# A change to a kernel

A Trainium2 kernel in Tile. Each change is traced through the code before it is run; then its result is given, and at the end why.

## The inputs

The reference program's inputs, by name, type and shape:

~~~text
L0_attn_x: float32 [4, 2048, 256]
L0_attn_w_qkv: float32 [768, 256]
L0_attn_w_out: float32 [256, 256]
L0_ffn_w_router: float32 [8, 256]
L0_ffn_w_gate: float32 [512, 256]
L0_ffn_w_down: float32 [8, 256, 512]
L0_c: float32 [4, 256]
L0_wmod: float32 [256, 1536]
~~~

## The kernel

This version passes the check below.

~~~python
import math
from contextlib import ExitStack
import concourse.bass as bass
import concourse.tile as tile
from concourse import mybir
from concourse.masks import make_block_diagonal, make_identity, make_upper_triangular
from concourse._compat import with_exitstack
F32 = mybir.dt.float32
AF = mybir.ActivationFunctionType
ALU = mybir.AluOpType
AX = mybir.AxisListType
P = 128
NB, L, D = 4, 2048, 256
DH = 16
NE = 8
HID = 512
N = NB * L
CAP = math.ceil(N / NE * 1.25)
G = 512
NT = G // P
GPB = L // G
NH = D // P
HPH = P // DH
NF = HID // P
LN_EPS = 1e-5
DEN_EPS = 1e-6
GATE_EPS = 1e-6
I32 = mybir.dt.int32
SLOTS = NE * CAP
O_GB, O_CW, O_TOK, W = D, 2 * D, 2 * D + NE, 2 * D + NE + 4
FAR = 65536.0
TPE = CAP // P
BLOCKS = [(i, min(4, TPE - i)) for i in range(0, TPE, 4)]
@with_exitstack
def adaln_block(ctx: ExitStack, tc, x, wqkvT, woutT, wrT, wgT, wdT, cT, wmod, out):
    nc = tc.nc
    PSUM = bass.MemoryType.PSUM
    const = ctx.enter_context(tc.tile_pool(name="const", bufs=1))
    ps = ctx.enter_context(tc.tile_pool(name="ps", bufs=2, space=PSUM))
    tokens = ctx.enter_context(ExitStack())
    xpool = tokens.enter_context(tc.tile_pool(name="xpool", bufs=4))
    def bank(name):
        return ps.tile([P, 512], F32, tag="bank", name=name)
    xg = x.rearrange("(g j p) d -> g p j d", p=P, j=NT)
    og = out.rearrange("(g j p) d -> g p j d", p=P, j=NT)
    xs = {}
    def load_x(g):
        xs[g] = xpool.tile([P, NT, D], F32, tag="x", name=f"x_{g}")
        nc.sync.dma_start(xs[g], xg[g])
    ident = const.tile([P, P], F32, name="ident")
    make_identity(nc, ident)
    tri = const.tile([P, P], F32, name="tri")
    make_upper_triangular(nc, tri, 1.0, diag=True)
    bd = const.tile([P, P], F32, name="bd")
    make_block_diagonal(nc, bd, DH)
    ones = const.tile([P, P], F32, name="ones")
    nc.gpsimd.memset(ones, 1.0)
    ones_g = const.tile([P, G], F32, name="ones_g")
    nc.gpsimd.memset(ones_g, 1.0)
    hsel = const.tile([P, HPH], F32, name="hsel")
    nc.gpsimd.memset(hsel, 1.0)
    nc.gpsimd.affine_select(
        out=hsel, in_=hsel, compare_op=ALU.is_ge, fill=0.0, base=0,
        pattern=[[-DH, HPH]], channel_multiplier=1,
    )
    nc.gpsimd.affine_select(
        out=hsel, in_=hsel, compare_op=ALU.is_ge, fill=0.0, base=DH - 1,
        pattern=[[DH, HPH]], channel_multiplier=-1,
    )
    par = const.tile([P, 2], F32, name="par")
    for q in range(2):
        nc.vector.tensor_reduce(par[:, q : q + 1], hsel[:, q::2], AX.X, ALU.add)
    tri8 = const.tile([P, NE, NE], F32, name="tri8")
    nc.gpsimd.memset(tri8, 1.0)
    nc.gpsimd.affine_select(
        out=tri8, in_=tri8, compare_op=ALU.is_gt, fill=0.0, base=0,
        pattern=[[1, NE], [-1, NE]], channel_multiplier=0,
    )
    hpick = const.tile([P, NH, 32], F32, name="hpick")
    nc.gpsimd.memset(hpick, 0.0)
    for h in range(NH):
        nc.gpsimd.tensor_copy(hpick[:, h, h * HPH : (h + 1) * HPH], hsel)
    spread = const.tile([P, NT, NH * HPH, DH], F32, name="spread")
    nc.gpsimd.memset(spread, 1.0)
    for j in range(NT):
        for s in (1, -1):
            nc.gpsimd.affine_select(
                out=spread[:, j], in_=spread[:, j], compare_op=ALU.is_ge, fill=0.0, base=-32 * j * s,
                pattern=[[-s, NH * HPH], [0, DH]], channel_multiplier=s,
            )
    mhalf = const.tile([P, NT], F32, name="mhalf")
    nc.gpsimd.memset(mhalf, -0.5)
    vpads = []
    for i in range(2):
        vp = const.tile([P, NT, D // 32, 3, DH], F32, name=f"vpad{i}")
        nc.vector.memset(vp, 0.0)
        vpads.append(vp)
    slots = tc.dram_tile([SLOTS, W], F32, name="slots")
    free = const.tile([P, W], F32, name="free")
    nc.gpsimd.memset(free, 0.0)
    nc.gpsimd.memset(free[:, O_TOK : O_TOK + 1], FAR)
    tok0 = const.tile([P, NT], F32, name="tok0")
    nc.gpsimd.iota(tok0, pattern=[[P, NT]], base=0, channel_multiplier=1, allow_small_or_imprecise_dtypes=True)
    eoff = const.tile([P, NE], F32, name="eoff")
    nc.gpsimd.iota(eoff, pattern=[[CAP, NE]], base=-1, channel_multiplier=0, allow_small_or_imprecise_dtypes=True)
    wqkv_sb = const.tile([P, NH, 3 * D], F32, name="wqkv_sb")
    wout_sb = const.tile([P, NH, D], F32, name="wout_sb")
    wr_sb = const.tile([P, NH, NE], F32, name="wr_sb")
    wg_sb = const.tile([P, NH, HID], F32, name="wg_sb")
    wr32 = const.tile([P, NH, 32], F32, name="wr32")
    nc.gpsimd.memset(wr32, 0.0)
    modc = const.tile([P, 4, NH, NB], F32, name="modc")
    gab = const.tile([P, NB, 2, D], F32, name="gab")
    scb = const.tile([P, NB, 2, D], F32, name="scb")
    with tc.tile_pool(name="setup", bufs=1) as sp:
        c_sb = sp.tile([P, NH, NB], F32, name="c_sb")
        wmod_sb = sp.tile([P, NH, 6 * D], F32, name="wmod_sb")
        nc.scalar.dma_start(c_sb, cT.rearrange("(k p) b -> p k b", p=P))
        nc.scalar.dma_start(wmod_sb, wmod.rearrange("(k p) m -> p k m", p=P))
        load_x(0)
        nc.scalar.dma_start(wqkv_sb, wqkvT.rearrange("(k p) m -> p k m", p=P))
        nc.scalar.dma_start(wout_sb, woutT.rearrange("(k p) m -> p k m", p=P))
        nc.scalar.dma_start(wr_sb, wrT.rearrange("(k p) m -> p k m", p=P))
        nc.scalar.dma_start(wg_sb, wgT.rearrange("(k p) m -> p k m", p=P))
        load_x(1)
        th = sp.tile([P, NH, NB], F32, name="th_c")
        nc.scalar.activation(th, c_sb, AF.Tanh, scale=0.5)
        sc = sp.tile([P, NH, NB], F32, name="sc")
        nc.vector.scalar_tensor_tensor(sc, th, 1.0, c_sb, ALU.add, ALU.mult)
        nc.vector.tensor_scalar(sc, sc, 0.5, None, ALU.mult)
        sc_rep = sp.tile([P, NH * NB, P], F32, name="sc_rep")
        nc.vector.tensor_copy(
            sc_rep, sc.rearrange("p k b -> p (k b)").unsqueeze(2).to_broadcast([P, NH * NB, P])
        )
        pc = bank("pc")
        for i, m in enumerate((0, 1, 3, 4)):
            for h in range(NH):
                o = (i * NH + h) * NB
                for k in range(NH):
                    nc.tensor.matmul(
                        pc[:, o : o + NB],
                        wmod_sb[:, k, m * D + h * P : m * D + (h + 1) * P],
                        sc[:, k, :],
                        start=(k == 0),
                        stop=(k == NH - 1),
                    )
        nc.vector.tensor_copy(modc.rearrange("p a h b -> p (a h b)"), pc[:, : 4 * NH * NB])
        nc.vector.tensor_scalar(modc[:, 1::2], modc[:, 1::2], 1.0, None, ALU.add)
        nc.gpsimd.tensor_copy(wr32[:, :, :NE], wr_sb)
        for b in range(NB):
            pg = bank(f"pg_{b}")
            for i, m in enumerate((2, 5)):
                for k in range(NH):
                    nc.tensor.matmul(
                        pg[:, i * D : (i + 1) * D],
                        sc_rep[:, k * NB + b, :],
                        wmod_sb[:, k, m * D : (m + 1) * D],
                        start=(k == 0),
                        stop=(k == NH - 1),
                    )
            sgn = sp.tile([P, 2 * D], F32, tag="sgn", name=f"sgn_{b}")
            nc.vector.tensor_scalar(sgn, pg, 0.0, 2.0, ALU.is_ge, ALU.mult)
            neg = sp.tile([P, 2 * D], F32, tag="neg", name=f"neg_{b}")
            nc.vector.tensor_scalar(neg, pg, -1.0, 0.25, ALU.mult, ALU.max)
            nc.vector.tensor_tensor(neg, neg, pg, ALU.max)
            nc.vector.scalar_tensor_tensor(
                gab[:, b].rearrange("p a d -> p (a d)"), sgn, -1.0, neg, ALU.add, ALU.mult
            )
            pg = bank(f"pg2_{b}")
            for i, m in enumerate((3, 4)):
                for k in range(NH):
                    nc.tensor.matmul(
                        pg[:, i * D : (i + 1) * D],
                        sc_rep[:, k * NB + b, :],
                        wmod_sb[:, k, m * D : (m + 1) * D],
                        start=(k == 0),
                        stop=(k == NH - 1),
                    )
            nc.vector.tensor_copy(scb[:, b, 0, :], pg[:, :D])
            nc.vector.tensor_scalar(scb[:, b, 1, :], pg[:, D:], 1.0, None, ALU.add)
    ps_sc = tokens.enter_context(tc.tile_pool(name="ps_sc", bufs=1, space=PSUM))
    ps_o = tokens.enter_context(tc.tile_pool(name="ps_o", bufs=1, space=PSUM))
    ps_st = tokens.enter_context(tc.tile_pool(name="ps_st", bufs=1, space=PSUM))
    w1 = tokens.enter_context(tc.tile_pool(name="w1", bufs=1))
    w2 = tokens.enter_context(tc.tile_pool(name="w2", bufs=2))
    w4 = tokens.enter_context(tc.tile_pool(name="w4", bufs=4))
    small = tokens.enter_context(tc.tile_pool(name="small", bufs=2))
    hrows = []
    for i in range(2):
        hr = w1.tile([P, NT, W], F32, name=f"hrow{i}")
        nc.gpsimd.memset(hr[:, :, O_TOK:], 0.0)
        hrows.append(hr)
    def after(later, earlier):
        for e in earlier:
            tc.add_manual_dep(
                later.ins, e.ins.name, mybir.DependencyInfo(mybir.DependencyClass.Sync, mybir.DependencyReason.DATA),
                reason="rows in DRAM",
            )
    def apart(inst, group):
        tc.declare_no_dep(inst.ins, group=group, query=mybir.DependencyQuery.ANY_SYNC, reason="different rows")
        tc.add_to_no_dep_group(group, inst.ins)
    G_ = {}
    def normalise(g, which, src):
        n = f"{which}_{g}"
        st = small.tile([P, NT, 6], F32, tag="st", name=f"st{n}")
        mv = small.tile([P, NT, 2], F32, tag="mv", name=f"mv{n}")
        for j in range(NT):
            nc.vector.bn_stats(st[:, j, :], src[:, j, :])
        for j in range(NT):
            nc.vector.bn_aggr(mv[:, j, :], st[:, j, :])
        ve = small.tile([P, NT], F32, tag="ve", name=f"ve{n}")
        nc.vector.tensor_scalar(ve, mv[:, :, 1], LN_EPS, None, ALU.add)
        rstd = small.tile([P, NT], F32, tag="rstd", name=f"rstd{n}")
        nc.gpsimd.tensor_tensor(rstd, ve, mhalf, ALU.pow)
        nmr = small.tile([P, NT], F32, tag="nmr", name=f"nmr{n}")
        nc.vector.scalar_tensor_tensor(nmr, mv[:, :, 0], -1.0, rstd, ALU.mult, ALU.mult)
        xn = w1.tile([P, NT, D], F32, tag=f"xn{which}", name=f"xn{n}")
        for j in range(NT):
            nc.scalar.activation(
                xn[:, j, :], src[:, j, :], AF.Identity, bias=nmr[:, j : j + 1], scale=rstd[:, j : j + 1]
            )
        G_[f"xn{which}", g] = xn
    def to_features(g, which, m):
        b = g // GPB
        xn = G_.pop((f"xn{which}", g))
        hT = w1.tile([P, NH, G], F32, tag=f"hT{which}", name=f"hT{which}_{g}")
        for h in range(NH):
            pt = bank(f"pt{which}_{g}_{h}")
            for j in range(NT):
                nc.tensor.transpose(pt[:, j * P : (j + 1) * P], xn[:, j, h * P : (h + 1) * P], ident)
            nc.scalar.activation(
                hT[:, h, :], pt, AF.Identity,
                bias=modc[:, m, h, b : b + 1], scale=modc[:, m + 1, h, b : b + 1],
            )
        G_[f"hT{which}", g] = hT
    def project(g, name, h, o, bufs):
        if h == 0:
            G_[name, g] = w2.tile([P, NH, G], F32, tag=name, name=f"{name}_{g}", bufs=bufs)
        hT, dst = G_["hTa", g], G_[name, g]
        pq = bank(f"p{name}_{g}_{h}")
        for k in range(NH):
            nc.tensor.matmul(
                pq, wqkv_sb[:, k, o + h * P : o + (h + 1) * P], hT[:, k, :], start=(k == 0), stop=(k == NH - 1)
            )
        ex = w2.tile([P, G], F32, tag="ex", name=f"ex{name}_{g}_{h}")
        nc.scalar.activation(ex, pq, AF.Exp)
        re = w2.tile([P, G], F32, tag="re", name=f"re{name}_{g}_{h}")
        nc.scalar.activation(re, pq, AF.Relu)
        nc.vector.scalar_tensor_tensor(dst[:, h, :], ex, 1.0, re, ALU.min, ALU.add)
    def values(g, j):
        hT, vp = G_["hTa", g], vpads[g % 2]
        pv = bank(f"pv_{g}_{j}")
        for i in range(2):
            for k in range(NH):
                nc.tensor.matmul(
                    pv[:, i * D : (i + 1) * D],
                    hT[:, k, (j + i) * P : (j + i + 1) * P],
                    wqkv_sb[:, k, 2 * D : 3 * D],
                    start=(k == 0),
                    stop=(k == NH - 1),
                )
        for i in range(2):
            nc.scalar.copy(
                vp[:, j + i, :, 0::2, :],
                pv[:, i * D : (i + 1) * D].rearrange("p (a q e) -> p a q e", q=2, e=DH),
            )
    def keys_by_token(g):
        kT = G_["k", g]
        kk = G_["kk", g] = w2.tile([P, NT, NH, P], F32, tag="kk", name=f"kk_{g}")
        for j in range(0, NT, 2):
            pk = bank(f"pk_{g}_{j}")
            for i in range(2):
                for h in range(NH):
                    nc.tensor.transpose(
                        pk[:, (i * NH + h) * P : (i * NH + h + 1) * P],
                        kT[:, h, (j + i) * P : (j + i + 1) * P],
                        ident,
                    )
            nc.scalar.copy(kk[:, j : j + 2].rearrange("p j h s -> p (j h s)"), pk)
    def running_keys(g):
        kT, qT = G_["k", g], G_["q", g]
        zc = w2.tile([P, NH, G], F32, tag="zc", name=f"zc_{g}")
        zq = w1.tile([P, NH, G], F32, tag="zq", name=f"zq_{g}")
        for h in range(NH):
            nc.vector.tensor_tensor_scan(
                zc[:, h, :], ones_g, kT[:, h, :],
                0.0 if g % GPB == 0 else G_["zc", g - 1][:, h, G - 1 : G],
                ALU.mult, ALU.add,
            )
            nc.gpsimd.tensor_tensor(zq[:, h, :], zc[:, h, :], qT[:, h, :], ALU.mult)
        G_["zc", g], G_["zq", g] = zc, zq
        G_.pop(("zc", g - 1), None)
    def denominators(g):
        zq = G_.pop(("zq", g))
        pd = bank(f"pd_{g}")
        for h in range(NH):
            for j in range(NT):
                nc.tensor.matmul(
                    pd[32 * j : 32 * j + 32, :P], hpick[:, h, :], zq[:, h, j * P : (j + 1) * P],
                    start=(h == 0), stop=(h == NH - 1),
                )
        den = small.tile([P, P], F32, tag="den", name=f"den_{g}")
        nc.vector.tensor_scalar(den, pd[:, :P], DEN_EPS, None, ALU.max)
        rden = small.tile([P, P], F32, tag="rden", name=f"rden_{g}")
        nc.vector.reciprocal(rden, den)
        G_["rden", g] = rden
    def scaled_q(g):
        rden, qT = G_.pop(("rden", g)), G_.pop(("q", g))
        qs = w2.tile([P, NH, G], F32, tag="qs", name=f"qs_{g}")
        qeo = w2.tile([P, NH, 2, G], F32, tag="qeo", name=f"qeo_{g}")
        for h in range(NH):
            pr = bank(f"pr_{g}_{h}")
            for j in range(NT):
                nc.tensor.matmul(
                    pr[:, j * P : (j + 1) * P],
                    spread[:, j, h * HPH : (h + 1) * HPH, :].rearrange("p a e -> p (a e)"), rden,
                    start=True, stop=True,
                )
            nc.vector.tensor_tensor(qs[:, h, :], qT[:, h, :], pr, ALU.mult)
            for q in range(2):
                nc.scalar.activation(qeo[:, h, q, :], qs[:, h, :], AF.Copy, scale=par[:, q : q + 1])
        G_["qs", g], G_["qeo", g] = qs, qeo
    def scores(g, j):
        kT, qeo = G_["k", g], G_["qeo", g]
        cols = slice(j * P, (j + 1) * P)
        psc = ps_sc.tile([P, 4, NH, 2, P], F32, tag="psc", name=f"psc_{g}_{j}")
        for h in range(NH):
            for a in range(4):
                r = 32 * a
                nc.tensor.matmul(
                    psc[:, a, h], kT[r : r + 32, h, cols], qeo[r : r + 32, h, :, cols],
                    start=True, stop=True,
                )
        for m in range(2):
            at = w4.tile([P, 2 * NH * 2, P], F32, tag="at", name=f"at_{g}_{j}_{m}")
            nc.vector.tensor_tensor(
                at,
                psc[:, 2 * m : 2 * m + 2].rearrange("p i h q t -> p (i h q) t"),
                tri.unsqueeze(1).to_broadcast([P, 2 * NH * 2, P]),
                ALU.mult,
            )
            G_["at", g, j, m] = at.rearrange("p (i h q) t -> p i h q t", i=2, h=NH)
    def keep_state(g, j):
        if g % GPB == 0 and j == 0:
            G_["s_acc"] = w1.tile([P, NH, P], F32, tag="s_acc", name=f"s_acc_{g}")
        pst, vp, s_acc = ps_st.tile([P, 512], F32, tag="pst", name=f"pst_{g}_{j}"), vpads[g % 2], G_["s_acc"]
        for h in range(NH):
            nc.tensor.matmul(
                pst[:, h * P : (h + 1) * P], G_["kk", g][:, j, h, :], vp[:, j, h * 4 : h * 4 + 4, 0::2, :],
                start=True, stop=True,
            )
        flat = s_acc.rearrange("p h e -> p (h e)")
        if g % GPB == 0 and j == 0:
            nc.vector.tensor_copy(flat, pst[:, : NH * P])
        else:
            nc.vector.tensor_tensor(flat, flat, pst[:, : NH * P], ALU.add)
        s_msk = w2.tile([P, NH, P], F32, tag="s_msk", name=f"s_msk_{g}_{j}")
        nc.gpsimd.tensor_tensor(s_msk, s_acc, bd.unsqueeze(1).to_broadcast([P, NH, P]), ALU.mult)
        G_["s_new"] = s_msk
    def from_state(g, j):
        po = G_["po", g, j] = ps_o.tile([P, 512], F32, tag="po", name=f"po_{g}_{j}")
        if g % GPB == 0 and j == 0:
            return
        for h in range(NH):
            nc.tensor.matmul(
                po[:, h * P : (h + 1) * P], G_["s_old"][:, h, :], G_["qs", g][:, h, j * P : (j + 1) * P],
                start=(h == 0), stop=False,
            )
    def attend(g, j):
        po, vp = G_.pop(("po", g, j)), vpads[g % 2]
        att = [G_.pop(("at", g, j, m)) for m in range(2)]
        first = g % GPB == 0 and j == 0
        for h in range(NH):
            for q in range(2):
                for a in range(4):
                    nc.tensor.matmul(
                        po[32 * a : 32 * a + 32, h * P : (h + 1) * P],
                        vp[:, j, h * 4 + a, q : q + 2, :],
                        att[a // 2][:, a % 2, h, q, :],
                        start=(first and q == 0),
                        stop=(q == 1 and (first or h == NH - 1)),
                    )
        oT = w2.tile([P, NH, P], F32, tag="oT", name=f"oT_{g}_{j}")
        nc.scalar.copy(oT.rearrange("p h t -> p (h t)"), po[:, : NH * P])
        G_["oT", g, j] = oT
    def project_out(g, j):
        b = g // GPB
        if g % GPB == 0 and j == 0:
            wob = G_["wob"] = w1.tile([P, NH, D], F32, tag="wob", name=f"wob_{g}")
            for h in range(NH):
                nc.gpsimd.tensor_tensor(wob[:, h, :], wout_sb[:, h, :], gab[:, b, 0, :], ALU.mult)
        oT, xt = G_.pop(("oT", g, j)), xs[g]
        pw = bank(f"pw_{g}_{j}")
        for h in range(NH):
            nc.tensor.matmul(pw[:, :D], oT[:, h, :], G_["wob"][:, h, :], start=(h == 0), stop=(h == NH - 1))
        nc.vector.tensor_tensor(xt[:, j, :], xt[:, j, :], pw[:, :D], ALU.add)
    inits, to_slots, added = [], [], []
    def second_norm(g):
        b = g // GPB
        xt = xs.pop(g)
        added.append(nc.sync.dma_start(og[g], xt))
        hr = hrows[g % 2]
        if g % GPB < 2:
            nc.gpsimd.tensor_copy(
                hr[:, :, O_GB : O_GB + D], gab[:, b, 1, :].unsqueeze(1).to_broadcast([P, NT, D])
            )
        nc.gpsimd.tensor_scalar(hr[:, :, O_TOK], tok0, float(g * G), None, ALU.add)
        normalise(g, "m", xt)
        xn, h2 = G_["xnm", g], hr[:, :, :D]
        nc.gpsimd.tensor_tensor(h2, xn, scb[:, b, 1, :].unsqueeze(1).to_broadcast([P, NT, D]), ALU.mult)
        nc.gpsimd.tensor_tensor(h2, h2, scb[:, b, 0, :].unsqueeze(1).to_broadcast([P, NT, D]), ALU.add)
    def logits(g):
        hT = G_.pop(("hTm", g))
        pl = bank(f"pl_{g}")
        for k in range(NH):
            for j in range(NT):
                nc.tensor.matmul(
                    pl[32 * j : 32 * j + 32, :P], wr32[:, k, :], hT[:, k, j * P : (j + 1) * P],
                    start=(k == 0), stop=(k == NH - 1),
                )
        lgT = small.tile([P, P], F32, tag="lgT", name=f"lgT_{g}")
        nc.scalar.copy(lgT, pl[:, :P])
        G_["lgT", g] = lgT
    state = {}
    def ranks(g):
        lt = bank(f"lt_{g}")
        nc.tensor.transpose(lt[:, :P], G_.pop(("lgT", g)), ident)
        lg = lt[:, :P].rearrange("p (j e) -> p j e", j=NT)[:, :, :NE]
        def wide(t):
            return t.unsqueeze(2).to_broadcast([P, NT, NE])
        mx = small.tile([P, NT], F32, tag="mx", name=f"mx_{g}")
        nc.vector.tensor_reduce(mx, lg, AX.X, ALU.max)
        gt_ = small.tile([P, NT, NE], F32, tag="gates", name=f"gates_{g}")
        nc.vector.tensor_tensor(gt_, lg, wide(mx), ALU.subtract)
        nc.scalar.activation(gt_, gt_, AF.Exp)
        sm = small.tile([P, NT], F32, tag="sm", name=f"sm_{g}")
        nc.vector.tensor_reduce(sm, gt_, AX.X, ALU.add)
        nc.vector.reciprocal(sm, sm)
        nc.vector.tensor_tensor(gt_, gt_, wide(sm), ALU.mult)
        shape = [P, NT, NE, NE]
        other = gt_.unsqueeze(2).to_broadcast(shape)
        own = gt_.unsqueeze(3).to_broadcast(shape)
        ahead = small.tile(shape, F32, tag="ahead", name=f"ahead_{g}")
        nc.vector.tensor_tensor(ahead, other, own, ALU.is_gt)
        tie = small.tile(shape, F32, tag="tie", name=f"tie_{g}")
        nc.vector.tensor_tensor(tie, other, own, ALU.is_equal)
        nc.vector.tensor_tensor(tie, tie, tri8.unsqueeze(1).to_broadcast(shape), ALU.mult)
        nc.vector.tensor_tensor(ahead, ahead, tie, ALU.add)
        mask = small.tile([P, NT, NE], F32, tag="mask", name=f"mask_{g}")
        rank = small.tile([P, NT, NE], F32, tag="rank", name=f"rank_{g}")
        nc.vector.tensor_reduce(rank, ahead, AX.X, ALU.add)
        nc.vector.tensor_scalar(mask, rank, 1.5, None, ALU.is_lt)
        cnt = small.tile([P, NT + 1, NE], F32, tag="cnt", name=f"cnt_{g}")
        if g == 0:
            nc.gpsimd.memset(cnt[:, 0, :], 0.0)
        else:
            nc.gpsimd.tensor_copy(cnt[:, 0, :], state["cnt"][:, NT, :])
        for j in range(NT):
            nc.gpsimd.tensor_tensor(cnt[:, j + 1, :], cnt[:, j, :], mask[:, j, :], ALU.add)
        state["cnt"] = cnt
        G_["route", g] = gt_, mask, rank, cnt
    def dispatch(g):
        gt_, mask, rank, cnt = G_.pop(("route", g))
        hr = hrows[g % 2]
        def wide(t):
            return t.unsqueeze(2).to_broadcast([P, NT, NE])
        pp = bank(f"pp_{g}")
        nc.tensor.matmul(
            pp[:, : NT * NE], tri, mask.rearrange("p j e -> p (j e)"), start=True, stop=False
        )
        nc.tensor.matmul(
            pp[:, : NT * NE], ones, cnt[:, :NT, :].rearrange("p j e -> p (j e)"), start=False, stop=True
        )
        flat = gt_.rearrange("p j e -> p (j e)")
        slot = small.tile([P, NT, NE], F32, tag="slot", name=f"slot_{g}")
        sflat = slot.rearrange("p j e -> p (j e)")
        nc.vector.tensor_scalar(sflat, pp[:, : NT * NE], float(CAP) + 0.5, FAR, ALU.is_gt, ALU.mult)
        nc.vector.tensor_tensor(sflat, sflat, pp[:, : NT * NE], ALU.add)
        nc.vector.tensor_tensor(slot, slot, eoff.unsqueeze(1).to_broadcast([P, NT, NE]), ALU.add)
        keep = small.tile([P, NT, NE], F32, tag="keep", name=f"keep_{g}")
        kflat = keep.rearrange("p j e -> p (j e)")
        nc.vector.scalar_tensor_tensor(
            kflat, pp[:, : NT * NE], float(CAP) + 0.5, mask.rearrange("p j e -> p (j e)"), ALU.is_lt, ALU.mult
        )
        nc.vector.tensor_tensor(flat, flat, kflat, ALU.mult)
        s2 = small.tile([P, NT], F32, tag="s2", name=f"s2_{g}")
        nc.vector.tensor_reduce(s2, gt_, AX.X, ALU.add)
        nc.vector.tensor_scalar(s2, s2, GATE_EPS, None, ALU.add)
        nc.vector.reciprocal(s2, s2)
        nc.vector.scalar_tensor_tensor(
            hr[:, :, O_CW : O_CW + NE], gt_, 0.5, wide(s2), ALU.mult, ALU.mult
        )
        idx = small.tile([P, 2, NT], I32, tag="idx", name=f"idx_{g}")
        sel = small.tile([P, NT, NE], F32, tag="sel", name=f"sel_{g}")
        own_slot = small.tile([P, 2, NT], F32, tag="own_slot", name=f"own_slot_{g}")
        for c in range(2):
            nc.vector.scalar_tensor_tensor(sel, rank, float(c), slot, ALU.is_equal, ALU.mult)
            nc.vector.tensor_reduce(own_slot[:, c, :], sel, AX.X, ALU.add)
        nc.vector.tensor_copy(idx, own_slot)
        for i in range(g * NT, min((g + 1) * NT, TPE)):
            for e in range(NE):
                at = e * CAP + i * P
                init = nc.sync.dma_start(slots[at : at + P, :], free)
                apart(init, "to_slots")
                inits.append(init)
        for j in range(NT):
            for c in range(2):
                row = nc.gpsimd.indirect_dma_start(
                    out=slots[:, :],
                    out_offset=bass.IndirectOffsetOnAxis(ap=idx[:, c, j : j + 1], axis=0),
                    in_=hr[:, j, :],
                    in_offset=None,
                    bounds_check=SLOTS - 1,
                    oob_is_err=False,
                )
                apart(row, "to_slots")
                after(row, inits)
                to_slots.append(row)
    rows, wds = {}, {}
    def load_rows(e):
        wds[e] = e3.tile([P, NF, D], F32, tag="wd", name=f"wd_{e}", bufs=3)
        nc.scalar.dma_start(wds[e], wdT[:, e * D : (e + 1) * D].rearrange("(f p) d -> p f d", p=P))
        rows[e] = []
        for i, n in BLOCKS:
            r = e3.tile([P, 4, W], F32, tag="rows", name=f"rows_{e}_{i}")
            at = e * CAP + i * P
            load = nc.sync.dma_start(
                r[:, :n, :], slots[at : at + n * P, :].rearrange("(j p) w -> p j w", p=P)
            )
            after(load, to_slots)
            rows[e].append(r)
    def expert(e):
        xc = xcs[e % 2]
        toks = []
        for (i, n), r in zip(BLOCKS, rows[e]):
            tok = e6.tile([P, 4], I32, tag="tok", name=f"tok_{e}_{i}")
            nc.vector.tensor_copy(tok[:, :n], r[:, :n, O_TOK])
            toks.append(tok)
            for j in range(n):
                got = nc.gpsimd.indirect_dma_start(
                    out=xc[:, i + j, :],
                    out_offset=None,
                    in_=out[:, :],
                    in_offset=bass.IndirectOffsetOnAxis(ap=tok[:, j : j + 1], axis=0),
                    bounds_check=N - 1,
                    oob_is_err=False,
                )
                after(got, added)
        added.clear()
        for (i, n), r, tok in zip(BLOCKS, rows.pop(e), toks):
            m = n * P
            hT = e2.tile([P, NH, G], F32, tag="hT", name=f"hTe_{e}_{i}")
            for h in range(NH):
                pt = bank(f"pte_{e}_{i}_{h}")
                for j in range(n):
                    nc.tensor.transpose(pt[:, j * P : (j + 1) * P], r[:, j, h * P : (h + 1) * P], ident)
                nc.scalar.copy(hT[:, h, :m], pt[:, :m])
            hid = e2.tile([P, NF, G], F32, tag="hid", name=f"hid_{e}_{i}")
            for f in range(NF):
                ph = mbank(f"ph_{e}_{i}_{f}")
                for k in range(NH):
                    nc.tensor.matmul(
                        ph[:, :m],
                        wg_sb[:, k, f * P : (f + 1) * P],
                        hT[:, k, :m],
                        start=(k == 0),
                        stop=(k == NH - 1),
                    )
                th = e2.tile([P, G], F32, tag="th", name=f"th_{e}_{i}_{f}")
                nc.scalar.activation(th[:, :m], ph[:, :m], AF.Tanh, scale=0.5)
                nc.vector.scalar_tensor_tensor(hid[:, f, :m], th[:, :m], 1.0, ph[:, :m], ALU.add, ALU.mult)
            pe = ps_e.tile([P, 4, D], F32, tag="psc", name=f"pe_{e}_{i}")
            y = e2.tile([P, 4, D], F32, tag="y", name=f"y_{e}_{i}")
            for j in range(n):
                for f in range(NF):
                    nc.tensor.matmul(
                        pe[:, j, :],
                        hid[:, f, j * P : (j + 1) * P],
                        wds[e][:, f, :],
                        start=(f == 0),
                        stop=(f == NF - 1),
                    )
                nc.vector.scalar_tensor_tensor(
                    y[:, j, :], pe[:, j, :], r[:, j, O_CW + e : O_CW + e + 1], r[:, j, O_GB : O_GB + D],
                    ALU.mult, ALU.mult,
                )
                nc.vector.tensor_tensor(y[:, j, :], y[:, j, :], xc[:, i + j, :], ALU.add)
                put = nc.gpsimd.indirect_dma_start(
                    out=out[:, :],
                    out_offset=bass.IndirectOffsetOnAxis(ap=tok[:, j : j + 1], axis=0),
                    in_=y[:, j, :],
                    in_offset=None,
                    bounds_check=N - 1,
                    oob_is_err=False,
                )
                apart(put, f"expert_{e}")
                added.append(put)
    NG = N // G
    with tc.manual_schedule(engines={mybir.EngineType.PE}):
        normalise(0, "a", xs[0])
        to_features(0, "a", 0)
        load_x(2)
        normalise(1, "a", xs[1])
        for h in range(NH):
            project(0, "k", h, D, 2)
        for h in range(NH):
            project(0, "q", h, 0, 1)
        running_keys(0)
        values(0, 0)
        values(0, 2)
        denominators(0)
        keys_by_token(0)
        to_features(1, "a", 0)
        scaled_q(0)
        last = None
        for s in range((NG + 1) * NT + 1):
            g, j = divmod(s, NT)
            nxt = g + 1 if g + 1 < NG else None
            prv = g - 1 if g >= 1 else None
            if g < NG:
                scores(g, j)
            if last is not None:
                attend(*last)
            if nxt is not None and j == 2:
                denominators(nxt)
            if prv is not None and prv < NG and j == 3:
                logits(prv)
            if g < NG and not (g % GPB == GPB - 1 and j == NT - 1):
                keep_state(g, j)
            if j == 0:
                if nxt is not None:
                    project(nxt, "k", 0, D, 2)
                    project(nxt, "k", 1, D, 2)
                    project(nxt, "q", 0, 0, 1)
                if g >= 2:
                    dispatch(g - 2)
            elif j == 1:
                if nxt is not None:
                    project(nxt, "q", 1, 0, 1)
                    running_keys(nxt)
                    values(nxt, 0)
                if g + 2 < NG:
                    normalise(g + 2, "a", xs[g + 2])
                if g + 3 < NG:
                    load_x(g + 3)
            elif j == 2:
                if nxt is not None:
                    values(nxt, 2)
                if prv is not None and prv < NG:
                    to_features(prv, "m", 2)
                if nxt is not None:
                    scaled_q(nxt)
            else:
                if nxt is not None:
                    keys_by_token(nxt)
                if g + 2 < NG:
                    to_features(g + 2, "a", 0)
                if prv is not None and prv < NG:
                    ranks(prv)
            if last is not None:
                project_out(*last)
                if last[1] == NT - 1:
                    second_norm(last[0])
            last = None
            if g < NG:
                from_state(g, j)
                G_["s_old"] = G_.get("s_new")
                last = (g, j)
    tokens.close()
    ps_m = ctx.enter_context(tc.tile_pool(name="ps_m", bufs=2, space=PSUM))
    ps_e = ctx.enter_context(tc.tile_pool(name="ps_e", bufs=2, space=PSUM))
    def mbank(name):
        return ps_m.tile([P, 512], F32, tag="mbank", name=name)
    e2 = ctx.enter_context(tc.tile_pool(name="e2", bufs=2))
    e3 = ctx.enter_context(tc.tile_pool(name="e3", bufs=5))
    e6 = ctx.enter_context(tc.tile_pool(name="e6", bufs=6))
    xcs = []
    for i in range(2):
        xc = e2.tile([P, TPE, D], F32, tag=f"xc{i}", name=f"xc{i}", bufs=1)
        nc.vector.memset(xc, 0.0)
        xcs.append(xc)
    load_rows(0)
    for e in range(NE):
        if e + 1 < NE:
            load_rows(e + 1)
        expert(e)
def kernel(L0_attn_x, L0_attn_w_qkv, L0_attn_w_out, L0_ffn_w_router, L0_ffn_w_gate, L0_ffn_w_down, L0_c, L0_wmod):
    import numpy as np
    import concourse.bacc as bacc
    from concourse.bass_utils import run_bass_kernel_spmd
    def arr(a):
        return np.ascontiguousarray(np.asarray(a))
    ins = {
        "x": arr(L0_attn_x).reshape(N, D),
        "wqkvT": arr(np.asarray(L0_attn_w_qkv).T),
        "woutT": arr(np.asarray(L0_attn_w_out).T),
        "wrT": arr(np.asarray(L0_ffn_w_router).T),
        "wgT": arr(np.asarray(L0_ffn_w_gate).T),
        "wdT": arr(np.asarray(L0_ffn_w_down).transpose(2, 0, 1)).reshape(HID, NE * D),
        "cT": arr(np.asarray(L0_c).T),
        "wmod": arr(L0_wmod),
    }
    nc = bacc.Bacc("TRN2", target_bir_lowering=False, num_devices=1)
    aps = [
        nc.dram_tensor(f"in_{name}_dram", a.shape, mybir.dt.from_np(a.dtype), kind="ExternalInput").ap()
        for name, a in ins.items()
    ]
    o = nc.dram_tensor("out_0_dram", (N, D), F32, kind="ExternalOutput").ap()
    with tile.TileContext(nc) as tc:
        adaln_block(tc, *aps, o)
    r = run_bass_kernel_spmd(nc, [{f"in_{n}_dram": a for n, a in ins.items()}], core_ids=[0])
    return r.results[0]["out_0_dram"].reshape(NB, L, D)
~~~

## The check

Each version is built for the chip and then run in the instruction-level simulator with its race detector on. The run must end, and the outputs must be finite and agree with the reference within bounds. A version can fail by a data race, a semaphore race, a deadlock, NaN or inf, wrong values, a read of memory that it has not written, or a refusal by the build. The simulator fills memory that was never written with NaN and refuses most reads of bytes that still belong to an earlier tile. Tile gives a tile its slot at its first write; tiles of one tag take their slots in the order in which the code first writes them, while other ready work may be reordered; a deadlock over slots is found when the kernel is built.

## Change 1, to the kernel above

~~~diff
--- before.py
+++ after.py
@@ -196,23 +196,30 @@
                 later.ins, e.ins.name, mybir.DependencyInfo(mybir.DependencyClass.Sync, mybir.DependencyReason.DATA),
                 reason="rows in DRAM",
             )
-    def apart(inst, group):
+    def apart(inst, group, join=True):
         tc.declare_no_dep(inst.ins, group=group, query=mybir.DependencyQuery.ANY_SYNC, reason="different rows")
-        tc.add_to_no_dep_group(group, inst.ins)
+        if join:
+            tc.add_to_no_dep_group(group, inst.ins)
     G_ = {}
+    def stats(g, which, j, src):
+        if j == 0:
+            G_[f"st{which}"] = small.tile([P, NT, 6], F32, tag=f"st{which}", name=f"st{which}_{g}")
+        nc.vector.bn_stats(G_[f"st{which}"][:, j, :], src[:, j, :])
+    def spread_of(g, which):
+        n = f"{which}_{g}"
+        st = G_.pop(f"st{which}")
+        mv = small.tile([P, NT, 2], F32, tag=f"mv{which}", name=f"mv{n}")
+        for j in range(NT):
+            nc.vector.bn_aggr(mv[:, j, :], st[:, j, :])
+        ve = small.tile([P, NT], F32, tag=f"ve{which}", name=f"ve{n}")
+        nc.vector.tensor_scalar(ve, mv[:, :, 1], LN_EPS, None, ALU.add)
+        rstd = small.tile([P, NT], F32, tag=f"rstd{which}", name=f"rstd{n}")
+        nc.gpsimd.tensor_tensor(rstd, ve, mhalf, ALU.pow)
+        G_["mr", which] = mv, rstd
     def normalise(g, which, src):
         n = f"{which}_{g}"
-        st = small.tile([P, NT, 6], F32, tag="st", name=f"st{n}")
-        mv = small.tile([P, NT, 2], F32, tag="mv", name=f"mv{n}")
-        for j in range(NT):
-            nc.vector.bn_stats(st[:, j, :], src[:, j, :])
-        for j in range(NT):
-            nc.vector.bn_aggr(mv[:, j, :], st[:, j, :])
-        ve = small.tile([P, NT], F32, tag="ve", name=f"ve{n}")
-        nc.vector.tensor_scalar(ve, mv[:, :, 1], LN_EPS, None, ALU.add)
-        rstd = small.tile([P, NT], F32, tag="rstd", name=f"rstd{n}")
-        nc.gpsimd.tensor_tensor(rstd, ve, mhalf, ALU.pow)
-        nmr = small.tile([P, NT], F32, tag="nmr", name=f"nmr{n}")
+        mv, rstd = G_.pop(("mr", which))
+        nmr = small.tile([P, NT], F32, tag=f"nmr{which}", name=f"nmr{n}")
         nc.vector.scalar_tensor_tensor(nmr, mv[:, :, 0], -1.0, rstd, ALU.mult, ALU.mult)
         xn = w1.tile([P, NT, D], F32, tag=f"xn{which}", name=f"xn{n}")
         for j in range(NT):
@@ -278,18 +285,20 @@
                     )
             nc.scalar.copy(kk[:, j : j + 2].rearrange("p j h s -> p (j h s)"), pk)
     def running_keys(g):
-        kT, qT = G_["k", g], G_["q", g]
+        kT = G_["k", g]
         zc = w2.tile([P, NH, G], F32, tag="zc", name=f"zc_{g}")
-        zq = w1.tile([P, NH, G], F32, tag="zq", name=f"zq_{g}")
         for h in range(NH):
             nc.vector.tensor_tensor_scan(
                 zc[:, h, :], ones_g, kT[:, h, :],
                 0.0 if g % GPB == 0 else G_["zc", g - 1][:, h, G - 1 : G],
                 ALU.mult, ALU.add,
             )
-            nc.gpsimd.tensor_tensor(zq[:, h, :], zc[:, h, :], qT[:, h, :], ALU.mult)
-        G_["zc", g], G_["zq", g] = zc, zq
+        G_["zc", g] = zc
         G_.pop(("zc", g - 1), None)
+    def times_keys(g, h):
+        if h == 0:
+            G_["zq", g] = w1.tile([P, NH, G], F32, tag="zq", name=f"zq_{g}")
+        nc.gpsimd.tensor_tensor(G_["zq", g][:, h, :], G_["zc", g][:, h, :], G_["q", g][:, h, :], ALU.mult)
     def denominators(g):
         zq = G_.pop(("zq", g))
         pd = bank(f"pd_{g}")
@@ -333,13 +342,14 @@
                 )
         for m in range(2):
             at = w4.tile([P, 2 * NH * 2, P], F32, tag="at", name=f"at_{g}_{j}_{m}")
-            nc.vector.tensor_tensor(
+            masked = nc.vector.tensor_tensor(
                 at,
                 psc[:, 2 * m : 2 * m + 2].rearrange("p i h q t -> p (i h q) t"),
                 tri.unsqueeze(1).to_broadcast([P, 2 * NH * 2, P]),
                 ALU.mult,
             )
             G_["at", g, j, m] = at.rearrange("p (i h q) t -> p i h q t", i=2, h=NH)
+        return masked
     def keep_state(g, j):
         if g % GPB == 0 and j == 0:
             G_["s_acc"] = w1.tile([P, NH, P], F32, tag="s_acc", name=f"s_acc_{g}")
@@ -394,10 +404,11 @@
         for h in range(NH):
             nc.tensor.matmul(pw[:, :D], oT[:, h, :], G_["wob"][:, h, :], start=(h == 0), stop=(h == NH - 1))
         nc.vector.tensor_tensor(xt[:, j, :], xt[:, j, :], pw[:, :D], ALU.add)
-    inits, to_slots, added = [], [], []
+        stats(g, "m", j, xt)
+    to_slots, added = [], []
     def second_norm(g):
         b = g // GPB
-        xt = xs.pop(g)
+        xt = xs[g]
         added.append(nc.sync.dma_start(og[g], xt))
         hr = hrows[g % 2]
         if g % GPB < 2:
@@ -405,10 +416,11 @@
                 hr[:, :, O_GB : O_GB + D], gab[:, b, 1, :].unsqueeze(1).to_broadcast([P, NT, D])
             )
         nc.gpsimd.tensor_scalar(hr[:, :, O_TOK], tok0, float(g * G), None, ALU.add)
-        normalise(g, "m", xt)
-        xn, h2 = G_["xnm", g], hr[:, :, :D]
-        nc.gpsimd.tensor_tensor(h2, xn, scb[:, b, 1, :].unsqueeze(1).to_broadcast([P, NT, D]), ALU.mult)
-        nc.gpsimd.tensor_tensor(h2, h2, scb[:, b, 0, :].unsqueeze(1).to_broadcast([P, NT, D]), ALU.add)
+    def row_inputs(g, j):
+        b = g // GPB
+        h2 = hrows[g % 2][:, j, :D]
+        nc.gpsimd.tensor_tensor(h2, G_["xm", g][:, j, :], scb[:, b, 1, :], ALU.mult)
+        nc.gpsimd.tensor_tensor(h2, h2, scb[:, b, 0, :], ALU.add)
     def logits(g):
         hT = G_.pop(("hTm", g))
         pl = bank(f"pl_{g}")
@@ -497,25 +509,26 @@
             nc.vector.scalar_tensor_tensor(sel, rank, float(c), slot, ALU.is_equal, ALU.mult)
             nc.vector.tensor_reduce(own_slot[:, c, :], sel, AX.X, ALU.add)
         nc.vector.tensor_copy(idx, own_slot)
-        for i in range(g * NT, min((g + 1) * NT, TPE)):
-            for e in range(NE):
-                at = e * CAP + i * P
-                init = nc.sync.dma_start(slots[at : at + P, :], free)
-                apart(init, "to_slots")
-                inits.append(init)
-        for j in range(NT):
-            for c in range(2):
-                row = nc.gpsimd.indirect_dma_start(
-                    out=slots[:, :],
-                    out_offset=bass.IndirectOffsetOnAxis(ap=idx[:, c, j : j + 1], axis=0),
-                    in_=hr[:, j, :],
-                    in_offset=None,
-                    bounds_check=SLOTS - 1,
-                    oob_is_err=False,
-                )
-                apart(row, "to_slots")
-                after(row, inits)
-                to_slots.append(row)
+        G_["idx", g] = idx
+    def free_slots(i, then):
+        for e in range(NE):
+            at = e * CAP + i * P
+            init = nc.sync.dma_start(slots[at : at + P, :], free)
+            apart(init, "to_slots", join=False)
+            after(init, [then])
+    def send(g, j):
+        idx, hr = G_["idx", g], hrows[g % 2]
+        for c in range(2):
+            row = nc.gpsimd.indirect_dma_start(
+                out=slots[:, :],
+                out_offset=bass.IndirectOffsetOnAxis(ap=idx[:, c, j : j + 1], axis=0),
+                in_=hr[:, j, :],
+                in_offset=None,
+                bounds_check=SLOTS - 1,
+                oob_is_err=False,
+            )
+            apart(row, "to_slots")
+            to_slots.append(row)
     rows, wds = {}, {}
     def load_rows(e):
         wds[e] = e3.tile([P, NF, D], F32, tag="wd", name=f"wd_{e}", bufs=3)
@@ -596,71 +609,105 @@
                 apart(put, f"expert_{e}")
                 added.append(put)
     NG = N // G
-    with tc.manual_schedule(engines={mybir.EngineType.PE}):
-        normalise(0, "a", xs[0])
-        to_features(0, "a", 0)
-        load_x(2)
-        normalise(1, "a", xs[1])
-        for h in range(NH):
-            project(0, "k", h, D, 2)
-        for h in range(NH):
-            project(0, "q", h, 0, 1)
-        running_keys(0)
-        values(0, 0)
-        values(0, 2)
-        denominators(0)
-        keys_by_token(0)
-        to_features(1, "a", 0)
-        scaled_q(0)
+    ET = mybir.EngineType
+    with tc.manual_schedule(engines={ET.PE, ET.Activation, ET.DVE}):
+        for g in range(2):
+            for j in range(NT):
+                stats(g, "a", j, xs[g])
+            spread_of(g, "a")
+            normalise(g, "a", xs[g])
+            to_features(g, "a", 0)
+            if g == 0:
+                load_x(2)
+                for h in range(NH):
+                    project(0, "k", h, D, 2)
+                running_keys(0)
+                for h in range(NH):
+                    project(0, "q", h, 0, 1)
+                    times_keys(0, h)
+                values(0, 0)
+                values(0, 2)
+                denominators(0)
+                keys_by_token(0)
+                scaled_q(0)
         last = None
-        for s in range((NG + 1) * NT + 1):
+        for s in range((NG + 2) * NT):
             g, j = divmod(s, NT)
             nxt = g + 1 if g + 1 < NG else None
-            prv = g - 1 if g >= 1 else None
+            nrm = g + 2 if g + 2 < NG else None
+            prv = g - 1 if 0 <= g - 1 < NG else None
+            old = g - 2 if g >= 2 else None
+            def done(last=last):
+                if last is not None:
+                    project_out(*last)
+                    if last[1] == NT - 1:
+                        second_norm(last[0])
             if g < NG:
-                scores(g, j)
+                masked = scores(g, j)
+                if 2 <= s < TPE + 2:
+                    free_slots(s - 2, masked)
             if last is not None:
                 attend(*last)
             if nxt is not None and j == 2:
                 denominators(nxt)
-            if prv is not None and prv < NG and j == 3:
+            if prv is not None and j == 3:
                 logits(prv)
             if g < NG and not (g % GPB == GPB - 1 and j == NT - 1):
                 keep_state(g, j)
             if j == 0:
                 if nxt is not None:
                     project(nxt, "k", 0, D, 2)
+                done()
+                if nxt is not None:
                     project(nxt, "k", 1, D, 2)
                     project(nxt, "q", 0, 0, 1)
-                if g >= 2:
-                    dispatch(g - 2)
+                if prv is not None:
+                    spread_of(prv, "m")
+                if old is not None:
+                    dispatch(old)
+                if nxt is not None:
+                    running_keys(nxt)
+                    times_keys(nxt, 0)
             elif j == 1:
                 if nxt is not None:
                     project(nxt, "q", 1, 0, 1)
-                    running_keys(nxt)
+                    times_keys(nxt, 1)
+                if prv is not None:
+                    normalise(prv, "m", xs[prv])
+                    G_["xm", prv] = G_["xnm", prv]
+                done()
+                if nxt is not None:
                     values(nxt, 0)
-                if g + 2 < NG:
-                    normalise(g + 2, "a", xs[g + 2])
+                if nrm is not None:
+                    for i in range(NT):
+                        stats(nrm, "a", i, xs[nrm])
+                    spread_of(nrm, "a")
                 if g + 3 < NG:
                     load_x(g + 3)
             elif j == 2:
                 if nxt is not None:
                     values(nxt, 2)
-                if prv is not None and prv < NG:
+                done()
+                if prv is not None:
                     to_features(prv, "m", 2)
+                if nrm is not None:
+                    normalise(nrm, "a", xs[nrm])
                 if nxt is not None:
                     scaled_q(nxt)
             else:
                 if nxt is not None:
                     keys_by_token(nxt)
-                if g + 2 < NG:
-                    to_features(g + 2, "a", 0)
-                if prv is not None and prv < NG:
+                done()
+                if nrm is not None:
+                    to_features(nrm, "a", 0)
+                if prv is not None:
                     ranks(prv)
-            if last is not None:
-                project_out(*last)
-                if last[1] == NT - 1:
-                    second_norm(last[0])
+                    xs.pop(prv)
+            if old is not None:
+                send(old, j)
+            if prv is not None and j >= 1:
+                for i in {1: (0,), 2: (1, 2), 3: (3,)}[j]:
+                    row_inputs(prv, i)
             last = None
             if g < NG:
                 from_state(g, j)
~~~

### Trace

1. Hunks in order.
 - `apart` gains `join`.
 - `normalise` splits into `stats`, `spread_of` and `normalise`, with per-phase tags `sta/stm`, `mva/mvm` and so on in `small` (bufs=2).
 - `running_keys` loses its `zq` product to `times_keys(g, h)`.
 - `scores` returns the last mask multiply.
 - `project_out` adds `stats(g, "m", j, xt)`, and `second_norm` keeps `xs[g]`.
 - `row_inputs` writes `hrows[g % 2][:, j, :D]`.
 - `dispatch` ends at `G_["idx", g]`; `free_slots` and `send` carry the DRAM writes, and `after(row, inits)` disappears.
 - The manual schedule covers PE, Activation and DVE, and the loop runs `(NG + 2) * NT` steps.

2. Constants: N=8192, CAP=1280, TPE=10, NG=16, GPB=4, 72 steps. Old loop: 69 steps.

3. `free_slots(s - 2, masked)` runs under `2 <= s < TPE + 2`, so s=2..11 clears blocks i=0..9 of all eight experts, 1280 rows each. All of `slots` is filled. `masked` is bound in the same `if g < NG` branch (g is 0 to 2), so no unbound name.

4. Does a row still wait for the clears? The removed wait is `after(row, inits)`. A clear calls `apart(init, "to_slots", join=False)`: it declares no dependence on members of the group, but does not become a member. A row is exempt only from members, which are now rows. Its output is `slots[:, :]`, overlapping every earlier clear, so the ordinary write-after-write edge from clear to row stands. If the first row's whole-tensor record hides clears from a second row, the first row has already waited on them, and both likely issue from GpSimd in that order. The wait is therefore kept by `if join:`.

5. What of clears issued after some rows? Clears i=6..9 go at s=8..11, while `send(0, 0..3)` goes at the same steps and nothing makes those clears wait for group 0's rows. Group 0 has 512 tokens, and one expert takes at most 512 of them, at positions 0..511, blocks 0..3, cleared at s=2..5. `send(1, 0)` is at s=12 and reaches position 1023 at most, with all clears already ahead of it in program order. Overflow positions get `FAR` and fall to `bounds_check=SLOTS - 1`. The unordered pairs touch different rows. The expert loads keep `after(load, to_slots)`, and every row of the last group stands behind all clears.

6. Tail: `old` is g-2, so g=17 dispatches and sends group 15 over j=0..3. `prv` is 15 at g=16 and None at g=17. `ranks(15)` is at s=67, `dispatch(15)` at s=68, last send s=71. All 16 groups are sent.

7. `done(last=last)` binds the previous step's pair before `last = None`. It is called once in each j branch. At s=4, `done` gives `project_out(0, 3)`, hence `stats(0, "m", 3)` and `second_norm(0)`; then `spread_of(0, "m")` pops `G_["stm"]`. The next `stats(1, "m", 0)` comes at s=5 and makes a new tile. All four columns of `st` are written before `bn_aggr`. `normalise(0, "m")` at s=5 pops `("mr", "m")`, set at s=4. For "a", stats and spread are at j=1, normalise at j=2, features at j=3; each name has a writer before its reader.

8. x tiles, bufs=4. At j=1 of group g, `load_x(g + 3)` needs the slot of x_{g-1}. Its last readers are the `og` store at j=0 and `normalise(prv, "m", xs[prv])` at j=1, both written before the load; `xs.pop(prv)` at j=3 only drops a Python name. The slot frees.

9. Does the in-order ACT and DVE program close a cycle over a single-slot tag?
 - `xnm`: written at j=1, read by `to_features` at j=2 and `row_inputs(prv, 3)` at j=3, rewritten next group at j=1.
 - `xna`: written j=2, consumed j=3; in the prologue group 0's transposes precede group 1's normalise.
 - `hTa`: group g+1's copy is read by projections at j=0,1 and values at j=1,2; g+2's copy is written at j=3. In the prologue `values(0, 2)` precedes `to_features(1, "a", 0)`.
 - `q` and `zq`: new tiles at j=0, old readers at j=2 of the preceding group.
 Every reuse has all old readers earlier in the code. GpSimd's reorderable work depends only on earlier-written work, so no cycle appears.

10. `zc`, bufs=2: at j=0 `zc_{g+1}` reads the last column of `zc_g`; `zc_{g-1}` had its last reader one group before. `running_keys(nxt)` follows both k projections, `times_keys(nxt, 0)` follows q head 0, and head 1 follows at j=1. `denominators(nxt)` at j=2 finds both halves.

11. PSUM `bank`, bufs=2: `done` now places `pw` between two k projections, but each bank's reader follows its matmuls before a third bank is requested. `psc`, `po` and `pst` keep their order; `psc` takes 4 banks, the total stays 2+4+1+1=8.

12. `hrows`: at group g, rows of g-2 leave one buffer while `row_inputs(g-1, …)` fills the other. `second_norm(g)` rewrites the first at the next j=0, after `send(g-2, 3)` in code, so the tracked write-after-read edge applies. Indices (0,), (1,2), (3,) cover all four j. `row_inputs` operands are SBUF only, legal for GpSimd, which the Trainium skill's PSUM page bars from PSUM.

13. Stale vpad? `values(nxt, 0)` at j=1 overwrites the buffer last read by `attend(g-1, 3)` at j=0. Ordered.

14. Space: the doubled tags add about 224 bytes × 2 bufs, 448 bytes. The token phase sums to about 201,200 bytes per partition, against the roughly 208 KiB (212,992) that the Trainium skill's SBUF page gives as usable. The margin exceeds 11 KiB.

15. The clears wait on `masked`, a DVE op earlier in the code, so SP cannot block DVE circularly: load_x and stores behind a clear depend only on earlier work.

16. Nothing open remains. The riskiest access is the row scatter against the clears without `after(row, inits)`; the non-joining `if join:` keeps its edge, and the 512-per-group bound separates the later clears. A pass is forecast; residual doubt is the builder's treatment of the one-sided exemption.

Verdict before the run: it passes the check (chance of passing: 85 in 100).

### Result

The version passed the check. It also gave the right result on a Trainium2 chip.

## Why change 1 passed

A near version failed with a data race:

~~~text
RaceCondition: Single-core race (core 0)
WRITE(slots_116) without proper synchronization with prior op WRITE(slots_116) that updates DMAHW3_49 to 32, but this WRITE only waited on DMAHW3_49 >= 16. Both are SDMA packets (numbered per (queue, engine) ring, over the whole run, in the order their producers registered them): prior is packets on HWDGE queue of SP (qSPDynamicHW) engines 0,1,2,3,4,5,6,7,8,9,10,11,12,13,14,15 (#5 on engine 0); current is packet #0 on SWDGE queue 0 (qPoolDynamic) engine 0: different DMA queues, and nothing but a waited semaphore orders packets across queues. Remedy: wait the earlier DMA's semaphore before issu [cut]
[cut]
~~~

From that version to this one:

~~~diff
--- before.py
+++ after.py
@@ -197,7 +197,8 @@
                 reason="rows in DRAM",
             )
-    def apart(inst, group):
+    def apart(inst, group, join=True):
         tc.declare_no_dep(inst.ins, group=group, query=mybir.DependencyQuery.ANY_SYNC, reason="different rows")
-        tc.add_to_no_dep_group(group, inst.ins)
+        if join:
+            tc.add_to_no_dep_group(group, inst.ins)
     G_ = {}
     def stats(g, which, j, src):
@@ -405,5 +406,5 @@
         nc.vector.tensor_tensor(xt[:, j, :], xt[:, j, :], pw[:, :D], ALU.add)
         stats(g, "m", j, xt)
-    inits, to_slots, added = [], [], []
+    to_slots, added = [], []
     def second_norm(g):
         b = g // GPB
@@ -514,7 +515,6 @@
             at = e * CAP + i * P
             init = nc.sync.dma_start(slots[at : at + P, :], free)
-            apart(init, "to_slots")
+            apart(init, "to_slots", join=False)
             after(init, [then])
-            inits.append(init)
     def send(g, j):
         idx, hr = G_["idx", g], hrows[g % 2]
@@ -529,5 +529,4 @@
             )
             apart(row, "to_slots")
-            after(row, inits)
             to_slots.append(row)
     rows, wds = {}, {}
~~~

The weakest place is the first scatter in `send` against the clears from `free_slots`. Both write `slots`, the clears on SP's queue and the rows on Pool's.

Here `apart(init, "to_slots", join=False)` exempts a clear from the rows but keeps it out of the group. A row, exempt only from members, therefore keeps its ordinary write-after-write edge to every overlapping earlier clear.

In the near version the clears joined, and only `after(row, inits)` should have ordered the rows. Its message shows Pool's packet #0 waiting for `DMAHW3_49 >= 16` where the clear needs 32. Packet #5 on SP's queue is likely the clear of block 0 for expert 1, after four x loads and one clear. That clear precedes the row in the code, so the hand-added edge did not yield its wait. Why the builder lost it is not printed. In the first kernel `after(row, inits)` was the printed protection, and that kernel passed.

Later clears need no wait on rows: group 0 reaches positions up to 511, cleared at s=2 to 5, and group 1 starts sending at s=12, after the last clear at s=11.

The deciding rule, from the message and the Trainium skill's DMA page: only a waited completion semaphore orders two DMAs on different queues.

The trace in hindsight. The forecast was right. Steps 4 and 5 decided it: a non-joining clear keeps the edge from clear to row, and the per-group bound of 512 separates the later clears. Step 4 reads the one-sided exemption from the helper's names, since the builder's code is not printed; step 16 admits that doubt, and the result settles it for this build. The near version adds what the trace could not see: the removed `after(row, inits)` was not a sufficient order with the clears in `free_slots`. The space figures hold with 32-byte padding: 448 bytes added, 201,248 in all.

To carry over. When DMAs to one DRAM tensor are exempted from tracking as a group and some are moved, check which pairs the exemption covers and that each overlapping pair still gets a tracked edge; a hand-added dependence may not become the needed wait.
